# Deeper software pipelining of the one-hot transposes in the edge-product loop, with batched tile-index loads on the tensor engine and the scalar engine's count work split in two

A Trainium2 kernel in raw Bass, reviewed for correctness before it was run.

## The reference

~~~python
import numpy as np
import jax
import jax.numpy as jnp
def _softmax(x, axis=-1):
    return jax.nn.softmax(x, axis=axis)
def _gelu(x):
    return jax.nn.gelu(x, approximate=True)
def _silu(x):
    return jax.nn.silu(x)
def _sigmoid(x):
    return jax.nn.sigmoid(x)
def _layernorm(x, axis=-1, eps=1e-05):
    m = jnp.mean(x, axis=axis, keepdims=True)
    v = jnp.var(x, axis=axis, keepdims=True)
    return (x - m) / jnp.sqrt(v + eps)
def _scatter_add(tgt, idx, src, axis=0):
    return tgt.at[idx].add(src)
def _segment_sum(src, seg, n):
    return jax.ops.segment_sum(src, seg, n)
kernel_name = 'mk_gnn_resnorm_d4_gnn_r32_3aa79d'
def setup_inputs(seed: int=0):
    np.random.seed(seed)
    _w = jnp.asarray
    def _rec_inputs():
        import jax
        import jax.numpy as jnp
        _gk = jax.random.key(seed)
        x = -0.000256 + 0.5003 * jax.random.normal(jax.random.fold_in(_gk, 1), (3125, 64), jnp.float32)
        _s = jax.random.randint(jax.random.fold_in(_gk, 2), (50000,), 0, 3125, jnp.int32)
        _d = jax.random.randint(jax.random.fold_in(_gk, 3), (50000,), 0, 3125, jnp.int32)
        _loop = jnp.arange(3125, dtype=jnp.int32)
        src = jnp.concatenate([_s, _d, _loop])
        dst = jnp.concatenate([_d, _s, _loop])
        _o = jnp.argsort(dst, stable=True)
        src = src[_o]
        dst = dst[_o]
        edge_type_8 = jax.random.randint(jax.random.fold_in(_gk, 13), (103125,), 0, 8, jnp.int32)
        return (x, src, dst, edge_type_8)
    x, src, dst, edge_type_8 = _rec_inputs()
    def _L0_gnn_setup():
        import jax, jax.numpy as jnp
        import numpy as np
        C = 0.01
        EPS = 1e-06
        MIN_NORM = 1e-10
        N_NODES = 50000
        N_EDGES = 12500
        IN_FEAT = 64
        OUT_FEAT = 64
        NUM_RELS = 8
        NUM_HEADS = 4
        SQRT_C = np.sqrt(C).astype(np.float32)
        def project_to_ball(x, c=C):
            norm = jnp.maximum(jnp.linalg.norm(x, axis=-1, keepdims=True), MIN_NORM)
            maxnorm = (1.0 - 1e-05) / np.sqrt(c)
            return jnp.where(norm > maxnorm, x * (maxnorm / norm), x)
        def log_map_zero(x, c=C):
            norm = jnp.maximum(jnp.linalg.norm(x, axis=-1, keepdims=True), MIN_NORM)
            t = jnp.clip(np.sqrt(c) * norm, MIN_NORM, 1.0 - 1e-05)
            return jnp.arctanh(t) * x / t
        def exp_map_zero(v, c=C):
            norm = jnp.maximum(jnp.linalg.norm(v, axis=-1, keepdims=True), MIN_NORM)
            t = np.sqrt(c) * norm
            return jnp.tanh(t) * v / t
        def mobius_add(x, y, c=C):
            xy = jnp.sum(x * y, axis=-1, keepdims=True)
            x2 = jnp.sum(x * x, axis=-1, keepdims=True)
            y2 = jnp.sum(y * y, axis=-1, keepdims=True)
            num = (1.0 + 2.0 * c * xy + c * y2) * x + (1.0 - c * x2) * y
            den = 1.0 + 2.0 * c * xy + c ** 2 * x2 * y2
            return num / jnp.maximum(den, MIN_NORM)
        def leaky_relu(x, slope=0.2):
            return jnp.where(x > 0, x, slope * x)
        key = jax.random.key(seed)
        k1, k2, k3, k4, k5, k6, k7 = jax.random.split(key, 7)
        h = jax.random.normal(k1, (N_NODES, IN_FEAT), dtype=jnp.float32) * 0.5
        h = project_to_ball(h)
        rel_weight = jax.random.normal(k2, (NUM_RELS, NUM_HEADS, IN_FEAT, OUT_FEAT), dtype=jnp.float32) * 0.125
        attn_vec = jax.random.normal(k3, (NUM_RELS, NUM_HEADS, OUT_FEAT), dtype=jnp.float32) * 0.125
        rel_emb = jax.random.normal(k4, (NUM_RELS, IN_FEAT), dtype=jnp.float32) * 0.1
        src = jax.random.randint(k5, (N_EDGES,), 0, N_NODES, dtype=jnp.int32)
        dst = jax.random.randint(k6, (N_EDGES,), 0, N_NODES, dtype=jnp.int32)
        etype = jax.random.randint(k7, (N_EDGES,), 0, NUM_RELS, dtype=jnp.int32)
        return {'h_hyper': h, 'rel_weight': rel_weight, 'attn_vec': attn_vec, 'rel_emb': rel_emb, 'src': src, 'dst': dst, 'etype': etype}
    _L0_gnn_all = _L0_gnn_setup()
    _L0_gnn_in = {k: v for k, v in _L0_gnn_all.items() if k in ('rel_weight', 'attn_vec', 'rel_emb')}
    del _L0_gnn_all
    def _L1_gnn_setup():
        import jax, jax.numpy as jnp
        import numpy as np
        N_NODES = 3125
        N_EDGES = 100000
        D = 64
        key = jax.random.key(seed)
        k1, k2, k3, k4, k5 = jax.random.split(key, 5)
        x = jax.random.normal(k1, (N_NODES, D), dtype=jnp.float32)
        src = jax.random.randint(k2, (N_EDGES,), 0, N_NODES, dtype=jnp.int64)
        dst = jax.random.randint(k3, (N_EDGES,), 0, N_NODES, dtype=jnp.int64)
        W = jax.random.normal(k4, (D, D), dtype=jnp.float32) / np.sqrt(D)
        b = jax.random.normal(k5, (D,), dtype=jnp.float32) * 0.01
        return {'x': x, 'src': src, 'dst': dst, 'W': W, 'b': b}
    _L1_gnn_all = _L1_gnn_setup()
    _L1_gnn_in = {k: v for k, v in _L1_gnn_all.items() if k in ('W', 'b')}
    del _L1_gnn_all
    def _L2_gnn_setup():
        import jax, jax.numpy as jnp
        import numpy as np
        N_NODES = 3125
        N_EDGES = 1250000
        D_FEAT = 64
        UNITS = 64
        key = jax.random.key(seed)
        k1, k2, k3 = jax.random.split(key, 3)
        features = jax.random.normal(k1, (N_NODES, D_FEAT), dtype=jnp.float32)
        edge_index = jax.random.randint(k2, (2, N_EDGES), 0, N_NODES, dtype=jnp.int64)
        weight = jax.random.normal(k3, (D_FEAT, UNITS), dtype=jnp.float32) * (1.0 / np.sqrt(D_FEAT))
        bias = jnp.zeros((UNITS,), dtype=jnp.float32)
        return {'features': features, 'edge_index': edge_index, 'weight': weight, 'bias': bias}
    _L2_gnn_all = _L2_gnn_setup()
    _L2_gnn_in = {k: v for k, v in _L2_gnn_all.items() if k in ('weight', 'bias')}
    del _L2_gnn_all
    def _L3_gnn_setup():
        import jax, jax.numpy as jnp
        import numpy as np
        key = jax.random.key(seed)
        k1, k2, k3 = jax.random.split(key, 3)
        N_SRC, N_DST, E, D = (3125, 3125, 50000, 64)
        h = jax.random.normal(k1, (N_SRC, D), dtype=jnp.float32)
        src_idx = jax.random.randint(k2, (E,), 0, N_SRC, dtype=jnp.int32)
        dst_idx = jax.random.randint(k3, (E,), 0, N_DST, dtype=jnp.int32)
        return {'h': h, 'src_idx': src_idx, 'dst_idx': dst_idx, 'num_src': N_SRC, 'num_dst': N_DST}
    _L3_gnn_all = _L3_gnn_setup()
    _L3_gnn_in = {k: v for k, v in _L3_gnn_all.items() if k in ()}
    del _L3_gnn_all
    return {'x': x, 'src': src, 'dst': dst, 'edge_type_8': edge_type_8, 'L0_gnn_rel_weight': _L0_gnn_in['rel_weight'], 'L0_gnn_attn_vec': _L0_gnn_in['attn_vec'], 'L0_gnn_rel_emb': _L0_gnn_in['rel_emb'], 'L1_gnn_W': _L1_gnn_in['W'], 'L1_gnn_b': _L1_gnn_in['b'], 'L2_gnn_weight': _L2_gnn_in['weight'], 'L2_gnn_bias': _L2_gnn_in['bias']}
def reference(x, src, dst, edge_type_8, L0_gnn_rel_weight, L0_gnn_attn_vec, L0_gnn_rel_emb, L1_gnn_W, L1_gnn_b, L2_gnn_weight, L2_gnn_bias):
    import jax
    import jax.numpy as jnp
    def _L0_gnn_ref(h_hyper, rel_weight, attn_vec, rel_emb, src, dst, etype):
        import jax, jax.numpy as jnp
        import numpy as np
        C = 0.01
        EPS = 1e-06
        MIN_NORM = 1e-10
        N_NODES = 50000
        N_EDGES = 12500
        IN_FEAT = 64
        OUT_FEAT = 64
        NUM_RELS = 8
        NUM_HEADS = 4
        SQRT_C = np.sqrt(C).astype(np.float32)
        def project_to_ball(x, c=C):
            norm = jnp.maximum(jnp.linalg.norm(x, axis=-1, keepdims=True), MIN_NORM)
            maxnorm = (1.0 - 1e-05) / np.sqrt(c)
            return jnp.where(norm > maxnorm, x * (maxnorm / norm), x)
        def log_map_zero(x, c=C):
            norm = jnp.maximum(jnp.linalg.norm(x, axis=-1, keepdims=True), MIN_NORM)
            t = jnp.clip(np.sqrt(c) * norm, MIN_NORM, 1.0 - 1e-05)
            return jnp.arctanh(t) * x / t
        def exp_map_zero(v, c=C):
            norm = jnp.maximum(jnp.linalg.norm(v, axis=-1, keepdims=True), MIN_NORM)
            t = np.sqrt(c) * norm
            return jnp.tanh(t) * v / t
        def mobius_add(x, y, c=C):
            xy = jnp.sum(x * y, axis=-1, keepdims=True)
            x2 = jnp.sum(x * x, axis=-1, keepdims=True)
            y2 = jnp.sum(y * y, axis=-1, keepdims=True)
            num = (1.0 + 2.0 * c * xy + c * y2) * x + (1.0 - c * x2) * y
            den = 1.0 + 2.0 * c * xy + c ** 2 * x2 * y2
            return num / jnp.maximum(den, MIN_NORM)
        def leaky_relu(x, slope=0.2):
            return jnp.where(x > 0, x, slope * x)
        E = src.shape[0]
        N = h_hyper.shape[0]
        R, H, din, dh = rel_weight.shape
        h_t = log_map_zero(h_hyper)
        h_src_t = h_t[src]
        msg_t = jnp.zeros((E, H, dh), dtype=h_hyper.dtype)
        for r in range(R):
            xr = jnp.where((etype == r)[:, None], h_src_t, 0.0)
            msg_t = msg_t + jnp.einsum('ei,hio->eho', xr, rel_weight[r])
        msg_h = exp_map_zero(msg_t)
        diff = mobius_add(h_hyper[src], -h_hyper[dst])
        diff_t = log_map_zero(diff)
        av = attn_vec[etype]
        score = leaky_relu(jnp.einsum('ed,ehd->eh', diff_t, av))
        m = jax.ops.segment_max(score, dst, num_segments=N)
        ex = jnp.exp(score - m[dst])
        denom = jax.ops.segment_sum(ex, dst, num_segments=N)
        alpha = ex / denom[dst]
        nsq = jnp.sum(msg_h * msg_h, axis=-1)
        lam = 2.0 / (1.0 - C * nsq + EPS)
        w = alpha * lam
        num = jax.ops.segment_sum(w[..., None] * msg_h, dst, num_segments=N)
        den = jax.ops.segment_sum(w, dst, num_segments=N) + EPS
        mid = project_to_ball(num / den[..., None])
        agg_t = jnp.mean(log_map_zero(mid), axis=1)
        h_new = exp_map_zero(agg_t)
        return h_new
    def _L1_gnn_ref(x, src, dst, W, b):
        import jax, jax.numpy as jnp
        import numpy as np
        N_NODES = 3125
        N_EDGES = 100000
        D = 64
        n = x.shape[0]
        ones = jnp.ones_like(src, dtype=x.dtype)
        deg_out = jax.ops.segment_sum(ones, src, num_segments=n)
        deg_in = jax.ops.segment_sum(ones, dst, num_segments=n)
        norm_out = jnp.where(deg_out > 0, jax.lax.rsqrt(jnp.maximum(deg_out, 1.0)), 0.0)
        norm_in = jnp.where(deg_in > 0, jax.lax.rsqrt(jnp.maximum(deg_in, 1.0)), 0.0)
        h = x * norm_out[:, None] @ W
        msgs = jnp.take(h, src, axis=0)
        agg = jax.ops.segment_sum(msgs, dst, num_segments=n)
        return agg * norm_in[:, None] + b
    def _L2_gnn_ref(features, edge_index, weight, bias):
        import jax, jax.numpy as jnp
        import numpy as np
        N_NODES = 3125
        N_EDGES = 1250000
        D_FEAT = 64
        UNITS = 64
        num_nodes = features.shape[0]
        row = edge_index[0]
        col = edge_index[1]
        ones = jnp.ones(row.shape[0], dtype=features.dtype)
        degrees = jax.ops.segment_sum(ones, row, num_segments=num_nodes)
        deg_inv_sqrt = jnp.power(degrees, -0.5)
        deg_inv_sqrt = jnp.where(jnp.isfinite(deg_inv_sqrt), deg_inv_sqrt, 0.0)
        w = deg_inv_sqrt[row] * deg_inv_sqrt[col]
        msgs = features[col] * w[:, None]
        propagated = jax.ops.segment_sum(msgs, row, num_segments=num_nodes)
        h = propagated @ weight + bias
        return jax.nn.relu(h)
    def _L3_gnn_ref(h, src_idx, dst_idx, num_src, num_dst):
        import jax, jax.numpy as jnp
        import numpy as np
        ones = jnp.ones(src_idx.shape[0], dtype=h.dtype)
        out_deg = jnp.clip(jax.ops.segment_sum(ones, src_idx, num_segments=num_src), 1.0)
        in_deg = jnp.clip(jax.ops.segment_sum(ones, dst_idx, num_segments=num_dst), 1.0)
        norm_src = out_deg ** (-1.0)
        norm_dst = in_deg ** (-1.0)
        feat_src = h * norm_src[:, None]
        msgs = feat_src[src_idx]
        rst = jax.ops.segment_sum(msgs, dst_idx, num_segments=num_dst)
        return rst * norm_dst[:, None]
    edge_index = jnp.stack([src, dst])
    x = _layernorm(x + _L0_gnn_ref(x, L0_gnn_rel_weight, L0_gnn_attn_vec, L0_gnn_rel_emb, src, dst, edge_type_8), axis=-1)
    x = _layernorm(x + _L1_gnn_ref(x, src, dst, L1_gnn_W, L1_gnn_b), axis=-1)
    x = _layernorm(x + _L2_gnn_ref(x, edge_index, L2_gnn_weight, L2_gnn_bias), axis=-1)
    x = _layernorm(x + _L3_gnn_ref(x, src, dst, 3125, 3125), axis=-1)
    return x
_drawn_inputs = setup_inputs
def setup_inputs(seed=0):
    import zlib
    import numpy as np
    out = dict(_drawn_inputs(seed))
    spreads = {'L2_gnn_bias': (0.0, 0.1)}
    factors = {'L1_gnn_b': 4.939}
    for name, (base, spread) in spreads.items():
        noise = np.random.default_rng([zlib.crc32(name.encode()), seed]).standard_normal(out[name].shape)
        drawn = base * np.exp(spread * noise) if base else spread * noise
        out[name] = jnp.asarray(drawn.astype(out[name].dtype))
    for name, factor in factors.items():
        out[name] = (out[name] * factor).astype(out[name].dtype)
    return out
~~~

## The kernel before

This version passed the check below.

Parts that the change does not touch are left out, as marked.

~~~python
from contextlib import ExitStack
import concourse.bass as bass
from concourse import mybir
P = 128
F32 = mybir.dt.float32
F16 = mybir.dt.float16
BF16 = mybir.dt.bfloat16
I32 = mybir.dt.int32
ALU = mybir.AluOpType
ACT = mybir.ActivationFunctionType
X = mybir.AxisListType.X
N, D = 3125, 64
E = 103125
R, H = 8, 4
NT = -(-N // P)
FULL = N // P
REST = N - FULL * P
NP = NT * P
PAIR = 2 * P
PAIR_ROWS = 408
EP = PAIR_ROWS * PAIR
WIN = 8
WINS = -(-N // WIN)
BLOCKS = EP // P
PI, PC = 108, 4
ITEMS = PI * PC
COLS = 2 * ITEMS
CELLS = NT * WIN
CI, CC = 108, 12
CITEMS = CI * CC
STEP = 3
ROUND = 4 * STEP
SPAN = ROUND + 1
S = 4
STEPS = COLS // S
BODY = 8
# ... lines 37 to 39 left out
NODE = D + 1 + R * H
HEAD = D + 2
MSG = H * HEAD
OUTC = MSG + 1
PAD_DST = 4000.0
C = 0.01
T_MAX = 1.0 - 1e-05
MAXNORM = (1.0 - 1e-05) / 0.1
def wait(eng, sem, value):
    eng.wait_ge(sem, value)
    eng.nop(nofuse=True)
def chain(eng, sem, start=0):
    count = [start]
    def step(ins):
        count[0] += 1
        ins.then_inc(sem, 1)
        eng.wait_ge(sem, count[0])
        return ins
    return step
class Scope:
# ... lines 60 to 65 left out
    def sb(self, name, shape, dt=F32):
        return self.ctx.enter_context(self.nc.sbuf_tensor(f"{self.name}_{name}", shape, dt))
    def ps(self, name, shape, dt=F32):
        return self.ctx.enter_context(self.nc.psum_tensor(f"{self.name}_{name}", shape, dt))
    def sem(self, name):
        return self.ctx.enter_context(self.nc.semaphore(f"{self.name}_{name}"))
# ... lines 72 to 116 left out
def constants(nc, g):
    with Scope(nc, "const") as s:
# ... lines 119 to 121 left out
        def _(pool):
# ... lines 123 to 126 left out
            pool.iota(g.count[:], [[1, P]], base=0, channel_multiplier=0,
                      allow_small_or_imprecise_dtypes=True).then_inc(made, 1)
            pool.iota(g.count_b[:], [[1, 2 * P]], base=0, channel_multiplier=0,
                      allow_small_or_imprecise_dtypes=True).then_inc(made, 1)
        @block.vector
        def _(dve):
# ... lines 133 to 137 left out
def stage_edges(nc, g, src, dst, et):
    with Scope(nc, "stage") as s:
# ... lines 140 to 148 left out
        def _(sp):
# ... lines 150 to 158 left out
            sp.wait_ge(stored, 8 * 16)
def walk(nc, g, s, name, row_len, lanes, cols, tile, tiles, unit):
    lr, lc = 102, EP // row_len // 102
    last = s.sb(f"{name}_last", [lr, lc], I32)
# ... lines 163 to 172 left out
    with Scope(nc, f"{name}_walk") as w:
# ... lines 174 to 176 left out
        def _(sp):
            ends = g.flat_dst.rearrange("(a b n) -> a b n", a=lr, n=row_len)
            sp.dma_start(last[:], ends[:, :, row_len - 1], allow_slow_non_contiguous=True).then_inc(loaded, 16)
        @block.gpsimd
        def _(pool):
            pool.iota(edge[:], [[tile, tiles - 1]], base=tile, channel_multiplier=0,
                      allow_small_or_imprecise_dtypes=True).then_inc(counted, 1)
            pool.iota(number[:], [[lanes, cols]], base=0, channel_multiplier=1,
                      allow_small_or_imprecise_dtypes=True).then_inc(counted, 1)
        @block.tensor
        def _(pe):
# ... lines 188 to 212 left out
def gather_rows(nc, g, name, flats, outs, row_int, lanes, cols, row_len, tile_int, tile_dram):
    with Scope(nc, f"{name}_rows") as w:
# ... lines 215 to 217 left out
        def _(pool):
            for flat, out in zip(flats, outs):
                for c in range(cols):
                    pool.indirect_dma_start(
                        out=out[:, c, :], out_offset=None, in_=flat.rearrange("(r n) -> r n", n=row_len),
                        in_offset=bass.IndirectOffsetOnAxis(ap=row_int[:, c:c + 1], axis=0)).then_inc(landed, 16)
            pool.wait_ge(landed, 16 * len(flats) * cols)
        @block.sync
        def _(sp):
            sp.dma_start(tile_dram[0:lanes * cols].rearrange("(c p) -> p c", p=lanes), tile_int[:],
                         allow_slow_non_contiguous=True).then_inc(stored, 16)
            sp.wait_ge(stored, 16)
def items_layer0(nc, g):
    with Scope(nc, "it0") as s:
# ... lines 232 to 237 left out
        with Scope(nc, "it0b") as q:
# ... lines 239 to 242 left out
            def _(dve):
# ... lines 244 to 257 left out
                for _, col in jobs:
                    for k in range(2):
                        n += 1
                        dve.wait_ge(turn, n)
                        dve.tensor_copy(col[:, 0:COLS].rearrange("p (c i k) -> p c i k", c=PC, k=2)[:, :, :, k],
                                        turned[k][:, :, 0:PI]).then_inc(copied, 1)
                dve.wait_ge(copied, n)
            @block.tensor
            def _(pe):
                pe.wait_ge(ready, 1)
                n = 0
                for arr, _ in jobs:
                    for k in range(2):
                        if n >= 2:
                            pe.wait_ge(copied, n - 1)
                        for c in range(PC):
                            m = pe.transpose(turned[k][:, c, 0:PI], arr[:, c, k * P:(k + 1) * P], g.ident[0:PI, 0:PI])
                        m.then_inc(turn, 1)
                        n += 1
            @block.sync
# ... lines 278 to 284 left out
def node_table(nc, g, attn_vec, xT, factor):
    with Scope(nc, "node") as s:
# ... lines 287 to 298 left out
        def _(sp):
            sp.dma_start(av[:], attn_vec.rearrange("r h d -> (r h) d")).then_inc(loaded, 16)
            sp.wait_ge(table, 1)
            sp.dma_start(g.node_dram.rearrange("(t p) d -> p t d", p=P), g.node[:]).then_inc(stored, 16)
            sp.wait_ge(stored, 16)
        @block.tensor
        def _(pe):
            pe.wait_ge(loaded, 16)
            pe.transpose(pv[0:D, 0:R * H], av[:], g.ident[0:R * H, 0:R * H]).then_inc(turn, 1)
            for n, q in enumerate(groups):
                if n >= 2:
                    pe.wait_ge(turned, n)
                for i in range(q, min(q + 4, NT)):
                    m = pe.transpose(px[n % 2][0:D, i - q, :], g.x[:, i, :], g.ident[:])
                m.then_inc(turn, 1)
            pe.wait_ge(turned, 1 + len(groups))
            for i in range(NT):
                a = i % half * R * H
# ... lines 317 to 322 left out
        def _(dve):
            v = chain(dve, own)
            dve.wait_ge(turn, 1)
            dve.tensor_copy(avT[:], pv[0:D, 0:R * H]).then_inc(turned, 1)
            for n, q in enumerate(groups):
                dve.wait_ge(turn, n + 2)
                k = min(4, NT - q)
                dve.tensor_copy(xT[:, q:q + k, :], px[n % 2][0:D, 0:k, :]).then_inc(turned, 1)
            v(dve.tensor_copy(g.node[:, :, 0:D], g.x[:]))
            v(dve.tensor_tensor(sq[:], g.x[:], g.x[:], ALU.mult))
# ... lines 333 to 407 left out
                v(dve.tensor_copy(row[:, b, :, D:D + 1], lam[:, b].unsqueeze(2)))
                v(dve.tensor_tensor(row[:, b, :, 0:D], pm[b][:], coef[:, b].unsqueeze(2).to_broadcast([P, R * H, D]), ALU.mult))
                dve.sem_inc(row_ready, 1)
def counts_scope(g, s, first_round):
    c = Shared()
    c.first_round = first_round
    c.lane, c.cell = s.sb("lane", [P, 2, STEP, P], BF16), s.sb("cell", [P, 2, STEP, CELLS], BF16)
    c.off = s.sb("off", [P, STEP, P], BF16)
    c.cell_now, c.lane_now = s.sb("cell_now", [P, 2 * ROUND]), s.sb("lane_now", [P, 2 * ROUND])
    c.part = [s.ps(f"counts{k}", [P, 2, 512]) for k in range(2)]
    c.own, c.lane_own, c.lane_ready, c.cell_ready, c.part_ready, c.copied, c.flush_ready, c.flushed = (
        s.sem(n) for n in ("counts_own", "lane_own", "lane_ready", "cell_ready", "counts_ready", "counts_copied",
                           "flush_ready", "flushed"))
    return c
def counts_tensor(pe, c, step, k):
    wait(pe, c.cell_ready, step + 1)
    wait(pe, c.lane_ready, step + 1)
    for j in range(STEP):
        m = pe.matmul(c.part[k][:, j // 2, j % 2 * CELLS:(j % 2 + 1) * CELLS], c.lane[:, k, j, :], c.cell[:, k, j, :],
                      start=True, stop=True)
    m.then_inc(c.part_ready, 1)
def counts_scalar_prime(act, c):
    act.sem_inc(c.copied, 4)
    act.sem_inc(c.flushed, 16)
def counts_scalar(act, g, c, r, k):
    if k == 0:
        act.copy(c.lane_now[:], g.minus_lane_col[:, bass.ds((r * 2 + c.first_round) * ROUND, 2 * ROUND)]).then_inc(c.lane_own, 1)
        act.wait_ge(c.lane_own, 1)
    for j in range(STEP):
        at = k * STEP + j
        m = act.activation(c.off[:, j, :], g.count_b[:, 0:P], ACT.Square, bias=c.lane_now[:, at:at + 1])
    m.then_inc(c.lane_own, 1)
    act.wait_ge(c.lane_own, 2 * k + 2)
    act.activation(c.lane[:, k % 2], c.off[:], ACT.Relu, bias=g.one[:], scale=-1.0).then_inc(c.lane_own, 1)
    act.wait_ge(c.lane_own, 2 * k + 3)
    act.sem_inc(c.lane_ready, 1)
    if k == BODY - 1:
        act.sem_clear(c.lane_own)
    wait(act, c.part_ready, r * BODY + k + 1)
    if k % 4 == 2:
        q = k // 4
        wait(act, c.flushed, r * 32 + 16 * q + 16)
        act.copy(g.windows[:, 1 - q, CELLS:].bitcast(F32), g.zeros[:])
    act.copy(g.got[:, k % 4, 0:2 * CELLS], c.part[k % 2][:, 0, 0:2 * CELLS])
    act.copy(g.got[:, k % 4, 2 * CELLS:], c.part[k % 2][:, 1, 0:CELLS]).then_inc(c.copied, 1)
def counts_sync(sp, g, c, last):
    rounds = CITEMS // ROUND // 2
    def flush(n, q, wait_for):
        wait_for(sp, c.flush_ready, n + 1)
        base = sp.value_load(g.base[0:1, bass.ds(n + c.first_round, 1)], min_val=0, max_val=WINS - 1)
        sp.dma_start(g.matrix_dram[:, bass.ds(base, ROUND), :].rearrange("p w c -> p (w c)"),
                     g.windows[:, q, 0:ROUND * CELLS]).then_inc(c.flushed, 16)
        wait_for(sp, c.flushed, n * 16 + 32)
    with sp.Fori(0, rounds // 2) as r:
        for q in range(2):
            flush(r * 2 + q, q, wait)
    if last:
        flush(rounds, 0, lambda eng, sem, value: eng.wait_ge(sem, value))
def window_starts(nc, g, items):
    return nc.values_load_multi_w_load_instructions(
        g.starts[0:1, items], engines=[mybir.EngineType.DVE], min_val=0, max_val=ROUND * CELLS,
        skip_runtime_bounds_check_because="from one item to the next the window goes up by at most one")[1]
def counts_vector(nc, dve, g, c, r, k, meanwhile=lambda j: None):
    step, q, two, four = r * BODY + k, k // 4, k % 2, k % 4
    if k == 0:
        c.n = 1
        dve.tensor_copy(c.cell_now[:], g.cell_col[:, bass.ds((r * 2 + c.first_round) * ROUND, 2 * ROUND)]).then_inc(c.own, 1)
    if four == 0:
        c.at = window_starts(nc, g, bass.ds((r * 2 + q + c.first_round) * ROUND, ROUND))
    wait(dve, c.copied, step + 3)
    if four == 0:
        c.n += 1
        dve.tensor_copy(g.windows[:, q, 0:CELLS], g.windows[:, 1 - q, bass.ds(c.at[0], CELLS)]).then_inc(c.own, 1)
    for j in range(STEP):
        i = four * STEP + j
        dve.wait_ge(c.own, c.n)
        to = g.windows[:, q, bass.ds(c.at[i], CELLS)] if i else g.windows[:, q, 0:CELLS]
        c.n += 1
        dve.tensor_tensor(to, to, g.got[:, four, j * CELLS:(j + 1) * CELLS], ALU.add).then_inc(c.own, 1)
        at = k * STEP + j
        if j < STEP - 1:
            meanwhile(j)
        m = dve.tensor_scalar(c.cell[:, two, j, :], g.count_b[:, 0:CELLS], c.cell_now[:, at:at + 1], None, ALU.is_equal)
    if four == 3:
        c.n += 1
# ... lines 493 to 498 left out
def counts_vector_last(nc, dve, g, c):
    dve.wait_ge(c.copied, STEPS + 4)
    at = window_starts(nc, g, slice(CITEMS, CITEMS + ROUND))
    dve.tensor_copy(g.windows[:, 0, 0:CELLS], g.windows[:, 1, bass.ds(at[0], CELLS)]).then_inc(c.own, 1)
    for i in range(ROUND):
        dve.wait_ge(c.own, i + 1)
# ... lines 505 to 529 left out
def gathers(pool, out, table, cols, idx, idx_ready, slot_free, landed):
    with pool.Fori(0, STEPS // BODY) as r:
        for k in range(BODY):
            step = r * BODY + k
            for free in slot_free:
                wait(pool, free, step + 1)
            if k % 4 == 0:
                pool.tensor_copy(idx[:, k // 4], cols[:, bass.ds(step * S, 4 * S)]).then_inc(idx_ready, 1)
                wait(pool, idx_ready, r * 2 + k // 4 + 1)
            for j in range(S):
                at = k % 4 * S + j
                pool.indirect_dma_start(
                    out=out[:, k % 4, j, :], out_offset=None, in_=table[:, :],
                    in_offset=bass.IndirectOffsetOnAxis(ap=idx[:, k // 4, at:at + 1], axis=0)).then_inc(landed[k % 4], 16)
def edge_products(nc, g, a):
    with Scope(nc, "prod") as s:
        idx = s.sb("idx", [P, 2, 4 * S], I32)
        xs = s.sb("xs", [P, 4, S, NODE])
        oh = s.sb("oh", [P, 2, S, P], BF16)
        ohT = s.sb("ohT", [P, 2, S, P])
        rel = s.sb("rel", [P, 2, S, R])
        prod = s.sb("prod", [P, 2, S, D])
        ws, wd = s.sb("ws", [P, 2, S, R * H]), s.sb("wd", [P, 2, S, R * H])
        turned = [s.ps(f"turned{k}", [P, S, P], BF16) for k in range(2)]
        xd = [s.ps(f"xd{k}", [P, S, P]) for k in range(2)]
        landed = [s.sem(f"landed{k}") for k in range(4)]
        idx_ready, slot_free, oh_ready, turn, ohT_ready, xd_ready, sq_taken, own, primed = (
            s.sem(n) for n in ("idx_ready", "slot_free", "oh_ready", "turn", "ohT_ready", "xd_ready", "sq_taken", "own",
                               "primed"))
        tiles = s.sb("tiles", [1, ITEMS + 2], I32)
        c = counts_scope(g, s, 0)
        block = s.block()
        OWN = 8
        @block.sync
        def _(sp):
            sp.dma_start(tiles[:, 0:ITEMS], g.tile0_dram[0:ITEMS].rearrange("(a n) -> a n", a=1)).then_inc(primed, 16)
            sp.wait_ge(primed, 17)
            counts_sync(sp, g, c, False)
        @block.gpsimd
        def _(pool):
            gathers(pool, xs, g.node_dram, g.src_col, idx, idx_ready, (slot_free, sq_taken), landed)
        @block.tensor
        def _(pe):
            pe.wait_ge(primed, 17)
            def targets(step, slot, wait_for):
                wait_for(pe, oh_ready, step + 1)
                for j in range(S):
                    m = pe.transpose(turned[slot][:, j, :], oh[:, slot, j, :], g.ident_b[:])
                m.then_inc(turn, 1)
                wait_for(pe, ohT_ready, step + 1)
                for j in range(2):
                    tile = pe.value_load(tiles[0:1, bass.ds(step * 2 + j, 1)], min_val=0, max_val=NT - 1)
                    for h in range(2):
                        m = pe.matmul(xd[slot][:, 2 * j + h, 0:NODE], ohT[:, slot, 2 * j + h, :],
                                      g.node[:, bass.ds(tile, 1), :].rearrange("p a d -> p (a d)"), start=True, stop=True)
                m.then_inc(xd_ready, 1)
            targets(0, 0, lambda eng, sem, value: eng.wait_ge(sem, value))
            with pe.Fori(0, STEPS // 2) as r:
                for k in range(2):
                    targets(r * 2 + k + 1, 1 - k, wait)
                    counts_tensor(pe, c, r * 2 + k, k)
        @block.scalar
        def _(act):
            counts_scalar_prime(act, c)
            act.sem_inc(sq_taken, 4)
            act.wait_ge(turn, 1)
            act.copy(ohT[:, 0], turned[0][:]).then_inc(ohT_ready, 1)
            with act.Fori(0, STEPS // BODY) as r:
                for k in range(BODY):
                    step = r * BODY + k
                    two = (k + 1) % 2
                    wait(act, turn, step + 2)
                    act.copy(ohT[:, two], turned[two][:]).then_inc(ohT_ready, 1)
                    wait(act, landed[k % 4], r * 128 + (k // 4) * 64 + 64)
                    act.copy(a.s2[:, bass.ds(step * S, S)], xs[:, k % 4, :, D]).then_inc(sq_taken, 1)
                    counts_scalar(act, g, c, r, k)
        @block.vector
        def _(dve):
            def one_hot(slot, cols):
                dve.tensor_tensor(oh[:, slot], g.count[:].unsqueeze(1).to_broadcast([P, S, P]),
                                  g.lane_col[:, cols].unsqueeze(2).to_broadcast([P, S, P]), ALU.is_equal).then_inc(oh_ready, 1)
            dve.memset(tiles[:, ITEMS:], 0).then_inc(primed, 1)
            dve.sem_inc(slot_free, 4)
            one_hot(0, slice(0, S))
            with dve.Fori(0, STEPS // BODY) as r:
                for k in range(BODY):
                    step = r * BODY + k
                    two, four = k % 2, k % 4
                    base = k * OWN
                    cols = bass.ds(step * S, S)
                    one_hot(1 - two, bass.ds(step * S + S, S))
                    dve.tensor_tensor(rel[:, two], g.count[:, 0:R].unsqueeze(1).to_broadcast([P, S, R]),
                                      g.et_col[:, cols].unsqueeze(2).to_broadcast([P, S, R]), ALU.is_equal).then_inc(own, 1)
                    counts_vector(nc, dve, g, c, r, k)
                    wait(dve, landed[four], r * 128 + (k // 4) * 64 + 64)
                    dve.wait_ge(own, base + 1)
                    picked = rel[:, two].unsqueeze(3).to_broadcast([P, S, R, H])
                    dve.tensor_tensor(ws[:, two].rearrange("p j (r h) -> p j r h", r=R),
                                      xs[:, four, :, D + 1:NODE].rearrange("p j (r h) -> p j r h", r=R), picked,
                                      ALU.mult).then_inc(own, 1)
                    wait(dve, xd_ready, step + 1)
                    dve.tensor_tensor(prod[:, two], xd[two][:, :, 0:D], xs[:, four, :, 0:D], ALU.mult).then_inc(own, 1)
                    dve.tensor_tensor(wd[:, two].rearrange("p j (r h) -> p j r h", r=R),
                                      xd[two][:, :, D + 1:NODE].rearrange("p j (r h) -> p j r h", r=R), picked,
                                      ALU.mult).then_inc(own, 1)
                    dve.wait_ge(own, base + 2)
                    dve.tensor_reduce(a.ps[:, cols, :], ws[:, two].rearrange("p j (r h) -> p j h r", r=R), X,
                                      ALU.add).then_inc(own, 1)
                    dve.wait_ge(own, base + 3)
                    dve.tensor_reduce(a.gram[:, cols], prod[:, two], X, ALU.add).then_inc(own, 1)
                    dve.wait_ge(own, base + 4)
                    dve.tensor_reduce(a.pd[:, cols, :], wd[:, two].rearrange("p j (r h) -> p j h r", r=R), X,
                                      ALU.add).then_inc(own, 1)
                    dve.tensor_copy(a.d2[:, cols], xd[two][:, :, D]).then_inc(own, 1)
                    dve.wait_ge(own, base + 8)
                    dve.sem_inc(slot_free, 1)
                dve.sem_clear(own)
                dve.sem_clear(c.own)
def edge_weights(nc, g, a):
    with Scope(nc, "wts") as s:
        w0, w1, w2, w3 = (s.sb(n, [P, COLS]) for n in ("w0", "w1", "w2", "w3"))
        own, n2_ready, norm_ready, ratio_ready, log_ready = (
            s.sem(n) for n in ("own", "n2_ready", "norm_ready", "ratio_ready", "log_ready"))
# ... lines 653 to 658 left out
        def _(dve):
# ... lines 660 to 668 left out
            v(dve.tensor_tensor(w1[:], w1[:], w3[:], ALU.mult))
            v(dve.tensor_tensor(a.ps[:], a.ps[:], w0[:].unsqueeze(2).to_broadcast([P, COLS, H]), ALU.mult))
            v(dve.tensor_tensor(a.pd[:], a.pd[:], w1[:].unsqueeze(2).to_broadcast([P, COLS, H]), ALU.mult))
            v(dve.tensor_tensor(a.ps[:], a.ps[:], a.pd[:], ALU.subtract))
            v(dve.scalar_tensor_tensor(w2[:], G, -2.0, w0[:], ALU.mult, ALU.mult))
# ... lines 674 to 683 left out
    SEQ = 8 * P
    BIG = -1e30
    with Scope(nc, "scan") as s:
# ... lines 687 to 704 left out
        def _(pe):
            n = 0
            for h in range(H):
                for q in range(0, 8, 4):
                    if n >= 2:
                        pe.wait_ge(taken, n - 1)
                    for m in range(q, q + 4):
                        last = pe.transpose(turned[n % 2][0:PI, m - q, :], a.ps[:, m::8, h], g.ident[:])
                    last.then_inc(turn, 1)
                    n += 1
            for d in range(2):
# ... lines 716 to 738 left out
        def _(dve):
            v = chain(dve, own)
            n = 0
            for h in range(H):
                for q in range(0, 8, 4):
                    dve.wait_ge(turn, n + 1)
                    dve.tensor_copy(sc[:, h, q * P:(q + 4) * P].rearrange("p (m e) -> p m e", m=4), turned[n % 2][0:PI]).then_inc(taken, 1)
                    n += 1
            dve.wait_ge(taken, n)
# ... lines 748 to 774 left out
            for h in range(H):
                for q in range(0, 8, 4):
                    dve.wait_ge(back, n + 1)
                    out = g.ex[:].rearrange("p (q m) h -> p m q h", m=8)[:, q:q + 4, :, h]
                    dve.tensor_copy(out, turned[n % 2][:, :, 0:PI]).then_inc(backed, 1)
                    n += 1
            dve.wait_ge(backed, n)
def edge_sums(nc, g):
    with Scope(nc, "sums") as s:
        SLOTS = 4
        idx = s.sb("idx", [P, 2, SLOTS * S], I32)
        msg = s.sb("msg", [P, SLOTS, S, MSG])
        val = s.sb("val", [P, 2, S, OUTC])
        oh = s.sb("oh", [P, 2, S, P])
        part = [s.ps(f"part{k}", [P, 2, 512]) for k in range(2)]
        tiles = s.sb("tiles", [1, ITEMS + 4], I32)
        landed = [s.sem(f"landed{k}") for k in range(SLOTS)]
        idx_ready, val_ready, part_ready, primed, own, cleared = (
            s.sem(n) for n in ("idx_ready", "val_ready", "part_ready", "primed", "own", "cleared"))
        c = counts_scope(g, s, CITEMS // ROUND // 2)
        block = s.block()
        @block.sync
        def _(sp):
            sp.wait_ge(cleared, 1)
            sp.dma_start(tiles[:, 4:], g.tile0_dram[0:ITEMS].rearrange("(a n) -> a n", a=1)).then_inc(primed, 16)
            sp.wait_ge(primed, 16)
            counts_sync(sp, g, c, True)
        @block.scalar
        def _(act):
            counts_scalar_prime(act, c)
            with act.Fori(0, STEPS // BODY) as r:
                for k in range(BODY):
                    counts_scalar(act, g, c, r, k)
        @block.gpsimd
        def _(pool):
            gathers(pool, msg, g.msg_dram, g.msg_col, idx, idx_ready, (val_ready,), landed)
        @block.tensor
        def _(pe):
            with pe.Fori(0, STEPS // 2) as r:
                for k in range(2):
                    wait(pe, val_ready, r * 2 + k + SLOTS + 1)
                    for j in range(2):
                        for h in range(2):
                            m = pe.matmul(part[k][:, j, 0:OUTC], oh[:, k, 2 * j + h, :], val[:, k, 2 * j + h, :],
                                          start=(h == 0), stop=(h == 1))
                    m.then_inc(part_ready, 1)
                    counts_tensor(pe, c, r * 2 + k, k)
        @block.vector
        def _(dve):
            def tiles_of(items):
                return nc.values_load_multi_w_load_instructions(
                    tiles[0:1, items], engines=[mybir.EngineType.DVE], min_val=0, max_val=NT - 1,
                    skip_runtime_bounds_check_because="an item's tile is a count of NT - 1 comparisons")[1]
            def add(part, at, j, before):
                if before:
                    dve.wait_ge(own, before)
                to = g.sums[:, bass.ds(at[j], 1), :].rearrange("p a c -> p (a c)")
                dve.tensor_tensor(to, to, part[:, j, 0:OUTC], ALU.add).then_inc(own, 1)
            dve.memset(tiles[:, 0:4], 0).then_inc(cleared, 1)
            dve.memset(g.sums[:], 0.0)
            dve.memset(val[:, :, :, MSG:OUTC], 1.0)
# ... lines 836 to 842 left out
            with dve.Fori(0, STEPS // BODY) as r:
                for k in range(BODY):
                    step = r * BODY + k
                    cols = bass.ds(step * S, S)
                    h = k % 2
                    if k % 4 == 0:
                        at = tiles_of(bass.ds((r * BODY + k) * 2, 8))
                    wait(dve, part_ready, step + 1)
                    dve.tensor_tensor(oh[:, h], g.count[:].unsqueeze(1).to_broadcast([P, S, P]),
                                      g.lane_col[:, cols].unsqueeze(2).to_broadcast([P, S, P]), ALU.is_equal)
                    at2 = at[2 * (k % 4):2 * (k % 4) + 2]
                    counts_vector(nc, dve, g, c, r, k, lambda j: add(part[h], at2, j, 2 * k + j))
                    wait(dve, landed[k % 4], r * 128 + (k // 4) * 64 + 64)
                    dve.tensor_tensor(val[:, h, :, 0:MSG].rearrange("p j (h c) -> p j h c", h=H),
                                      msg[:, k % 4].rearrange("p j (h c) -> p j h c", h=H),
# ... lines 858 to 867 left out
def finish_layer0(nc, g):
    with Scope(nc, "fin0") as s:
        TH = NT * H
# ... lines 871 to 927 left out
def items_matrix(nc, g):
    with Scope(nc, "cmi") as q:
# ... lines 930 to 946 left out
        def _(dve):
# ... lines 948 to 966 left out
            for col in (g.minus_lane_col, g.cell_col):
                for c in range(0, CC, 4):
                    n += 1
                    dve.wait_ge(turn, n)
                    dve.tensor_copy(col[:, c * CI:(c + 4) * CI].rearrange("p (c i) -> p c i", c=4),
                                    turned[(n - 1) % 2][:, :, 0:CI]).then_inc(copied, 1)
            dve.wait_ge(loaded, 16)
            dve.wait_ge(copied, n)
# ... lines 975 to 981 left out
        def _(pe):
            pe.wait_ge(ready, 1)
            n = 0
            for arr in jobs:
                for c in range(0, CC, 4):
                    if n >= 2:
                        pe.wait_ge(copied, n - 1)
                    for j in range(4):
                        m = pe.transpose(turned[n % 2][:, j, 0:CI], arr[:, c + j, :], g.ident[0:CI, 0:CI])
                    m.then_inc(turn, 1)
                    n += 1
def out_degrees(nc, g):
    with Scope(nc, "deg") as s:
# ... lines 995 to 998 left out
        BY_VECTOR = 13
# ... lines 1000 to 1018 left out
def graph_layer(nc, g, name, pre, reverse, scale_in, scale_out, w_dram, b_dram, relu, out=None):
    with Scope(nc, name) as s:
# ... lines 1021 to 1057 left out
        def _(act):
            if reverse:
                n = 0
                for i in range(NT):
                    for q in jgroups:
                        k = min(8, NT - q)
                        act.wait_ge(flip_turn, n + 1)
                        act.copy(flip[:, n % 2, 0:k, :], pt[n % 2][:, 0:k, :]).then_inc(flipped, 1)
                        n += 1
            layer_norm_scalar(act, st, var_ready, root_ready, 1)
        def times_w_tensor(pe, src):
            pe.wait_ge(loaded, 32)
            pe.wait_ge(ready, 1)
            for n, q in enumerate(groups):
# ... lines 1072 to 1074 left out
                for i in range(k):
                    m = pe.transpose(px[0:D, i, :], src[:, q + i, :], g.ident[:])
                m.then_inc(turn, 1)
                pe.wait_ge(turned, n + 1)
                for i in range(k):
                    m = pe.matmul(pw[:, i, :], xT[:, i, :], w[:], start=True, stop=True)
                m.then_inc(turn, 1)
        def times_w_vector(dve, out):
            for n, q in enumerate(groups):
                k = min(4, NT - q)
                dve.wait_ge(turn, 2 * n + 1)
                dve.tensor_copy(xT[:, 0:k, :], px[0:D, 0:k, :]).then_inc(turned, 1)
                dve.wait_ge(turn, 2 * n + 2)
                dve.tensor_copy(out[:, q:q + k, :], pw[:, 0:k, :]).then_inc(multiplied, 1)
            dve.wait_ge(multiplied, len(groups))
# ... lines 1090 to 1127 left out
        def _(dve):
# ... lines 1129 to 1153 left out
            layer_norm_vector(v, dve, g.x[:], agg[:], st, var_ready, root_ready, 1)
            if out is not None:
                dve.sem_inc(stored, 1)
class Shared:
    pass
def build(nc, x, src, dst, edge_type_8, rel_weight, attn_vec, rel_emb, W1, b1, W2, b2, out):
    g = Shared()
    g.x_in = x
    dram = lambda name, shape, dt=F32: nc.dram_tensor(name, shape, dt).ap()
    g.flat_src, g.flat_dst, g.flat_et = (dram(n, [EP], I32) for n in ("flat_src", "flat_dst", "flat_et"))
    g.key_dram = dram("keys", [ITEMS * PAIR + 2])
    g.node_dram = dram("node_table", [NP, NODE])
    g.msg_dram = dram("message_table", [NP * R, MSG])
    g.matrix_dram = dram("matrix", [P, WINS - 1 + ROUND, CELLS], F16)
    g.tile0_dram, g.tile1_dram = dram("tiles0", [ITEMS], I32), dram("tiles1", [CITEMS], I32)
    with Scope(nc, "g") as s:
        g.ident, g.ident_b, g.ident_h = s.sb("ident", [P, P]), s.sb("ident_b", [P, P], BF16), s.sb("ident_h", [P, P], F16)
        g.count, g.one, g.ones_b = s.sb("count", [P, P]), s.sb("one", [P, 1]), s.sb("ones_b", [P, P], BF16)
        g.count_b = s.sb("count_b", [P, 2 * P], BF16)
        g.x = s.sb("x", [P, NT, D])
        g.deg_in = s.sb("deg_in", [P, NT])
        g.per_deg, g.root_deg = s.sb("per_deg", [P, 2, NT]), s.sb("root_deg", [P, 2, NT])
        constants(nc, g)
        stage_edges(nc, g, src, dst, edge_type_8)
        items = Scope(nc, "items")
        g.minus_lane_col, g.cell_col = items.sb("minus_lane_col", [P, CITEMS]), items.sb("cell_col", [P, CITEMS])
        g.starts, g.base = items.sb("starts", [1, CITEMS + ROUND], I32), items.sb("base", [1, CITEMS // ROUND + 1], I32)
        g.windows, g.got = items.sb("windows", [P, 2, SPAN * CELLS], F16), items.sb("got", [P, 4, STEP * CELLS], F16)
        g.zeros = items.sb("zeros", [P, ROUND * CELLS // 2])
        items_matrix(nc, g)
        with Scope(nc, "l0") as l0:
            g.src_col, g.msg_col = (l0.sb(n, [P, COLS], I32) for n in ("src_col", "msg_col"))
            g.lane_col, g.et_col = l0.sb("lane_col", [P, COLS + 4]), l0.sb("et_col", [P, COLS])
            items_layer0(nc, g)
            g.ex = l0.sb("ex", [P, COLS, H])
            with Scope(nc, "l0n") as n0:
                g.node = n0.sb("node", [P, NT, NODE])
                with Scope(nc, "l0t") as t0:
                    xT, factor = t0.sb("xT", [D, NT, P]), t0.sb("factor", [P, NT])
                    node_table(nc, g, attn_vec, xT, factor)
                    message_table(nc, g, rel_weight, xT, factor)
                with Scope(nc, "l0a") as a0:
                    a = Shared()
                    a.s2, a.d2, a.gram = (a0.sb(n, [P, COLS]) for n in ("s2", "d2", "gram"))
                    a.ps, a.pd = a0.sb("ps", [P, COLS, H]), a0.sb("pd", [P, COLS, H])
                    edge_products(nc, g, a)
                    edge_weights(nc, g, a)
            g.sums = l0.sb("sums", [P, NT, OUTC])
            edge_sums(nc, g)
            finish_layer0(nc, g)
        items.__exit__(None, None, None)
        with Scope(nc, "m") as m:
            g.st = m.sb("st", [P, 2, NT])
            g.matrix = m.sb("matrix", [P, NP, NT], F16)
            load_matrix(nc, g)
            out_degrees(nc, g)
            deg_out, deg_in = 0, 1
            graph_layer(nc, g, "conv1", True, False, g.root_deg[:, deg_out], g.root_deg[:, deg_in], W1, b1, False)
            graph_layer(nc, g, "conv2", False, True, g.root_deg[:, deg_out], g.root_deg[:, deg_out], W2, b2, True)
            graph_layer(nc, g, "mean3", False, False, g.per_deg[:, deg_out], g.per_deg[:, deg_in], None, None, False, out)
_INS = ["x", "src", "dst", "edge_type_8", "L0_gnn_rel_weight", "L0_gnn_attn_vec", "L0_gnn_rel_emb", "L1_gnn_W",
        "L1_gnn_b", "L2_gnn_weight", "L2_gnn_bias"]
def kernel(**inputs):
    import numpy as _np
    import concourse.bacc as _bacc
    from concourse import mybir as _mybir
    from concourse.bass_utils import run_bass_kernel_spmd as _run
    nc = _bacc.Bacc("TRN2", target_bir_lowering=False, num_devices=1)
    arrays, args = {}, []
    for name in _INS:
        a = _np.ascontiguousarray(inputs[name])
        arrays[f"in_{name}"] = a
        args.append(nc.dram_tensor(f"in_{name}", a.shape, _mybir.dt.from_np(a.dtype), kind="ExternalInput").ap())
    args.append(nc.dram_tensor("out_0", (N, D), F32, kind="ExternalOutput").ap())
    build(nc, *args)
    r = _run(nc, [arrays], core_ids=[0])
    return r.results[0]["out_0"]
~~~

## The change

The edge-product loop should stop making TensorE wait on a round trip through ScalarE within one step. One-hots are built two steps ahead, so TensorE turns the one-hots of step + 2, then multiplies the already copied `ohT` of step + 1, then does the counts of the current step. The four tile numbers of a two-step trip are loaded together at its head, without runtime bounds checks. On ScalarE the lane preparation becomes `lanes_scalar` and runs before the wait for the transposes, so it fills time that was idle.

~~~diff
--- before.py
+++ after.py
@@ -428,9 +428,9 @@
     m.then_inc(c.part_ready, 1)
 def counts_scalar_prime(act, c):
     act.sem_inc(c.copied, 4)
     act.sem_inc(c.flushed, 16)
-def counts_scalar(act, g, c, r, k):
+def lanes_scalar(act, g, c, r, k):
     if k == 0:
         act.copy(c.lane_now[:], g.minus_lane_col[:, bass.ds((r * 2 + c.first_round) * ROUND, 2 * ROUND)]).then_inc(c.lane_own, 1)
         act.wait_ge(c.lane_own, 1)
     for j in range(STEP):
@@ -442,8 +442,9 @@
     act.wait_ge(c.lane_own, 2 * k + 3)
     act.sem_inc(c.lane_ready, 1)
     if k == BODY - 1:
         act.sem_clear(c.lane_own)
+def counts_scalar(act, g, c, r, k):
     wait(act, c.part_ready, r * BODY + k + 1)
     if k % 4 == 2:
         q = k // 4
         wait(act, c.flushed, r * 32 + 16 * q + 16)
@@ -570,36 +571,49 @@
             gathers(pool, xs, g.node_dram, g.src_col, idx, idx_ready, (slot_free, sq_taken), landed)
         @block.tensor
         def _(pe):
             pe.wait_ge(primed, 17)
-            def targets(step, slot, wait_for):
-                wait_for(pe, oh_ready, step + 1)
+            def turn_one_hots(slot):
                 for j in range(S):
                     m = pe.transpose(turned[slot][:, j, :], oh[:, slot, j, :], g.ident_b[:])
                 m.then_inc(turn, 1)
-                wait_for(pe, ohT_ready, step + 1)
+            def targets(slot, at):
                 for j in range(2):
-                    tile = pe.value_load(tiles[0:1, bass.ds(step * 2 + j, 1)], min_val=0, max_val=NT - 1)
                     for h in range(2):
                         m = pe.matmul(xd[slot][:, 2 * j + h, 0:NODE], ohT[:, slot, 2 * j + h, :],
-                                      g.node[:, bass.ds(tile, 1), :].rearrange("p a d -> p (a d)"), start=True, stop=True)
+                                      g.node[:, bass.ds(at[j], 1), :].rearrange("p a d -> p (a d)"), start=True, stop=True)
                 m.then_inc(xd_ready, 1)
-            targets(0, 0, lambda eng, sem, value: eng.wait_ge(sem, value))
+            def tiles_of(items):
+                return nc.values_load_multi_w_load_instructions(
+                    tiles[0:1, items], engines=[mybir.EngineType.PE], min_val=0, max_val=NT - 1,
+                    skip_runtime_bounds_check_because="an item's tile is a count of NT - 1 comparisons")[1]
+            for k in range(2):
+                pe.wait_ge(oh_ready, k + 1)
+                turn_one_hots(k)
+            pe.wait_ge(ohT_ready, 1)
+            targets(0, tiles_of(slice(0, 2)))
             with pe.Fori(0, STEPS // 2) as r:
+                at = tiles_of(bass.ds(r * 4 + 2, 4))
                 for k in range(2):
-                    targets(r * 2 + k + 1, 1 - k, wait)
-                    counts_tensor(pe, c, r * 2 + k, k)
+                    step = r * 2 + k
+                    wait(pe, oh_ready, step + 3)
+                    turn_one_hots(k)
+                    wait(pe, ohT_ready, step + 2)
+                    targets(1 - k, at[2 * k:2 * k + 2])
+                    counts_tensor(pe, c, step, k)
         @block.scalar
         def _(act):
             counts_scalar_prime(act, c)
             act.sem_inc(sq_taken, 4)
-            act.wait_ge(turn, 1)
-            act.copy(ohT[:, 0], turned[0][:]).then_inc(ohT_ready, 1)
+            for k in range(2):
+                act.wait_ge(turn, k + 1)
+                act.copy(ohT[:, k], turned[k][:]).then_inc(ohT_ready, 1)
             with act.Fori(0, STEPS // BODY) as r:
                 for k in range(BODY):
                     step = r * BODY + k
-                    two = (k + 1) % 2
-                    wait(act, turn, step + 2)
+                    two = k % 2
+                    lanes_scalar(act, g, c, r, k)
+                    wait(act, turn, step + 3)
                     act.copy(ohT[:, two], turned[two][:]).then_inc(ohT_ready, 1)
                     wait(act, landed[k % 4], r * 128 + (k // 4) * 64 + 64)
                     act.copy(a.s2[:, bass.ds(step * S, S)], xs[:, k % 4, :, D]).then_inc(sq_taken, 1)
                     counts_scalar(act, g, c, r, k)
@@ -609,16 +623,17 @@
                 dve.tensor_tensor(oh[:, slot], g.count[:].unsqueeze(1).to_broadcast([P, S, P]),
                                   g.lane_col[:, cols].unsqueeze(2).to_broadcast([P, S, P]), ALU.is_equal).then_inc(oh_ready, 1)
             dve.memset(tiles[:, ITEMS:], 0).then_inc(primed, 1)
             dve.sem_inc(slot_free, 4)
-            one_hot(0, slice(0, S))
+            for k in range(2):
+                one_hot(k, slice(k * S, (k + 1) * S))
             with dve.Fori(0, STEPS // BODY) as r:
                 for k in range(BODY):
                     step = r * BODY + k
                     two, four = k % 2, k % 4
                     base = k * OWN
                     cols = bass.ds(step * S, S)
-                    one_hot(1 - two, bass.ds(step * S + S, S))
+                    one_hot(two, bass.ds(step * S + 2 * S, S))
                     dve.tensor_tensor(rel[:, two], g.count[:, 0:R].unsqueeze(1).to_broadcast([P, S, R]),
                                       g.et_col[:, cols].unsqueeze(2).to_broadcast([P, S, R]), ALU.is_equal).then_inc(own, 1)
                     counts_vector(nc, dve, g, c, r, k)
                     wait(dve, landed[four], r * 128 + (k // 4) * 64 + 64)
@@ -803,8 +818,9 @@
         def _(act):
             counts_scalar_prime(act, c)
             with act.Fori(0, STEPS // BODY) as r:
                 for k in range(BODY):
+                    lanes_scalar(act, g, c, r, k)
                     counts_scalar(act, g, c, r, k)
         @block.gpsimd
         def _(pool):
             gathers(pool, msg, g.msg_dram, g.msg_col, idx, idx_ready, (val_ready,), landed)
@@ -1182,9 +1198,9 @@
         g.zeros = items.sb("zeros", [P, ROUND * CELLS // 2])
         items_matrix(nc, g)
         with Scope(nc, "l0") as l0:
             g.src_col, g.msg_col = (l0.sb(n, [P, COLS], I32) for n in ("src_col", "msg_col"))
-            g.lane_col, g.et_col = l0.sb("lane_col", [P, COLS + 4]), l0.sb("et_col", [P, COLS])
+            g.lane_col, g.et_col = l0.sb("lane_col", [P, COLS + 2 * S]), l0.sb("et_col", [P, COLS])
             items_layer0(nc, g)
             g.ex = l0.sb("ex", [P, COLS, H])
             with Scope(nc, "l0n") as n0:
                 g.node = n0.sb("node", [P, NT, NODE])
~~~

## The check

The check is the build for the chip, then a run in the instruction-level simulator with its race detector on. The run must end, and the outputs must be finite and agree with the reference within bounds. The ways it can end:

A. it passes
B. a data race: two accesses to the same memory (SBUF, PSUM or DRAM) that nothing orders, a PSUM bank conflict among them
C. a semaphore race: a wait that different increments can meet, or an increment or clear that is not ordered with a wait and can change what the wait sees
D. deadlock or hang: instructions wait on each other for ever, whether the build finds the cycle, the simulator stops, or the run times out
E. NaN or inf turns up in an output or on the way
F. wrong values: finite, but they differ from the reference by more than the check allows
G. a read of memory that was never written or still holds another tile's data, or an access out of bounds
H. the build refuses the kernel: no space, an operand or instruction that the hardware rules do not allow, or a check of the builder such as low-precision accumulation
I. the chip stops the program with an error

## The review, before the run

**Semaphore counts in `edge_products` (STEPS = 216).**
- `oh_ready` gets 2 + 216 = 218 increments, and PE's last wait is `step + 3` = 218.
- `turn` gets 218, and ACT's last wait is 218.
- `ohT_ready` gets 218, and PE's last wait is `step + 2` = 217.
- `xd_ready` gets 1 + 216 = 217, and DVE's last wait is 216.
- No wait lacks its increment. A step-by-step trace finds no cycle: PE at step p needs DVE's one-hot of step p and ACT's copy of step p-1.

**`turned` (PSUM).** PE rewrites `turned[k]` with index p+2 at step p. At step p-1 it waited `ohT_ready >= p+1`, so ACT's copy of index p is done. Step 0 is covered by `pe.wait_ge(ohT_ready, 1)`.

PE may now write one slot while ACT reads the other, which the old order excluded. Each slot is 1 KiB of bf16. With one bank per slot the total is 2 + 2 (`xd`) + 4 (`counts`) = 8 banks, which fits. If the allocator packs both slots into one bank, this becomes a bank conflict.

**`ohT`.** ACT writes index p+2 after `turn >= p+3`. That transpose follows `targets` of index p in PE order. Safe, step 0 included.

**`xd`.** PE writes index p+1 over p-1 after `oh_ready >= p+3`. DVE issues that one-hot only after `dve.wait_ge(own, base + 8)` of step p-1, so the reads are finished. Safe.

**`oh` (two slots).** DVE at step p runs `one_hot(two, bass.ds(step * S + 2 * S, S))` and overwrites index p with index p+2. PE's transposes of index p must be finished first.
- For p >= 2, DVE waited `xd_ready >= p` in step p-1. PE's `targets` of index p-1 follow the transposes of index p, so the order holds.
- For p = 1, `xd_ready >= 1` comes from the prologue `targets(0, ...)`, issued after both prologue transposes. It holds.
- For p = 0 there is nothing. DVE runs the prologue `one_hot(0)` and `one_hot(1)`, enters its own `Fori`, and its first instruction is `one_hot(0)` for columns 8 to 11. The first DVE wait on another engine is `wait(dve, c.copied, step + 3)` inside `counts_vector`, which comes later; `copied` is already primed with 4, so it would not help anyway.

PE cannot read index 0 before `pe.wait_ge(primed, 17)`, which includes a DMA of about 2 µs, and `oh_ready >= 1`. Three 512-element VectorE operations take roughly 2 µs. The third write therefore lands near or before PE's read of `oh[:, 0]`, and no semaphore orders the two.

The old code filled slot 1 at step 0 and reached slot 0 only at step 1, after `xd_ready >= 1`. The deeper prologue removed that cover. The two DVE writes to `oh[:, 0]` also have no wait between them. If the overlap went unreported, step 0 would use step 2's one-hots and the values would be wrong.

**Tile numbers.** `tiles_of(bass.ds(r * 4 + 2, 4))` ends at 430 + 4 = 434 = ITEMS + 2, in bounds. The tail is zeroed and `primed` is awaited before the first load. The call form is already used on DVE.

**`lane_col`.** The last one-hot reads columns 868 to 871 of 872. The fill of the tail is not shown. A `COLS:` slice would cover the wider tail, a fixed four-column slice would not.

**`lanes_scalar` and `counts_scalar`.** `c.lane[:, k % 2]` is rewritten after the previous step's `part_ready` wait, so step p-2's matmuls are done. `lane_own` still clears after its last wait. `c.part` stays ordered through `copied`, then `cell_ready`. In `edge_sums` the two halves run back to back in the old order.

**Numerics.** The arithmetic is unchanged.

The least trustworthy place is the first in-loop `one_hot` against the prologue transpose of `oh[:, 0]`.

A 0.05, B 0.81, C 0.02, D 0.02, E 0.01, F 0.05, G 0.02, H 0.02, I 0.00

Forecast: B

## The result

The version failed with a data race.

~~~text
RaceCondition: Single-core race (core 0)
WRITE(prod_oh) without proper synchronization with prior op WRITE(prod_oh) which is DVE instruction #439, but this WRITE is only synchronized with DVE instructions through #437.
Prior Instruction I-2549 : DVE TensorTensor out=[dt.bfloat16@prod_oh_set:[[1024, 128], [1, 512]]] in=[dt.float32@g_count_set:[[128, 128], [0, 4], [1, 128]], dt.float32@l0_lane_col_set:[[872, 128], [1, 4], [0, 128]]] op=AluOpType.is_equal  update:S[prod_oh_ready]++1
Current Instruction I-2556 : DVE TensorTensor out=[dt.bfloat16@prod_oh_set:[[1024, 128], [1, 512]]] in=[dt.float32@g_count_set:[[128, 128], [0, 4], [1, 128]], dt.float32@l0_lane_col_set:R[DVE_tmp_2565][[872, 128], [1, 4], [0, 128]]] op=AluOpType.is_equal  update:S[prod_oh_ready]++1
~~~

## The repair

A later version passed the same check. Against the failing version:

~~~diff
--- before.py
+++ after.py
@@ -620,18 +620,19 @@
         @block.vector
         def _(dve):
             def one_hot(slot, cols):
                 dve.tensor_tensor(oh[:, slot], g.count[:].unsqueeze(1).to_broadcast([P, S, P]),
                                   g.lane_col[:, cols].unsqueeze(2).to_broadcast([P, S, P]), ALU.is_equal).then_inc(oh_ready, 1)
             dve.memset(tiles[:, ITEMS:], 0).then_inc(primed, 1)
             dve.sem_inc(slot_free, 4)
             for k in range(2):
                 one_hot(k, slice(k * S, (k + 1) * S))
+            dve.wait_ge(turn, 1)
             with dve.Fori(0, STEPS // BODY) as r:
                 for k in range(BODY):
                     step = r * BODY + k
                     two, four = k % 2, k % 4
                     base = k * OWN
                     cols = bass.ds(step * S, S)
                     one_hot(two, bass.ds(step * S + 2 * S, S))
                     dve.tensor_tensor(rel[:, two], g.count[:, 0:R].unsqueeze(1).to_broadcast([P, S, R]),
                                       g.et_col[:, cols].unsqueeze(2).to_broadcast([P, S, R]), ALU.is_equal).then_inc(own, 1)
~~~

## Why

The fault lies between the new prologue and the first instruction of the VectorE loop. The prologue now fills both slots of `oh`: `one_hot(k, slice(k * S, (k + 1) * S))` for k = 0 and 1. The loop then opens with `one_hot(two, bass.ds(step * S + 2 * S, S))`. At step 0 `two` is 0, so this writes slot 0 again.

The tool's two instructions match this pair. The prior one reads `l0_lane_col` at a fixed place, as only the prologue calls do. The current one reads it through the register `R[DVE_tmp_2565]`, as only the loop call does. Both print the same output pattern with no offset, which fits slot 0. In the prologue slot 0 is written only by k = 0, and the loop first writes it at its first k, on the first trip.

VectorE waits for nothing between the two writes. The prologue write increments only `oh_ready`. VectorE never waits on `oh_ready`, and before the loop's first instruction it waits on nothing that follows from it. The detector therefore finds the engine "only synchronized with DVE instructions through #437", while the earlier write is #439. Which instructions carry #437 and #438 is not shown.

The earlier version had only `one_hot(0, slice(0, S))` in the prologue, and at step 0 it wrote slot 1. It reached slot 0 at step 1, after `wait(dve, xd_ready, step + 1)` at step 0 had passed with the value 1. That increment came from `targets(0, ...)`, which began by waiting on `oh_ready` and turning slot 0, so the write and its readers were ordered. Building two steps ahead moved the rewrite of slot 0 in front of that wait.

The same gap leaves a second pair unordered: TensorE's prologue transposes read `oh[:, 0]`, and the loop's first one-hot may overwrite it. The tool stopped at the write-write pair, so a report of this second one is not run.

The repair adds one line, `dve.wait_ge(turn, 1)`, before the loop. TensorE raises `turn` to 1 on the last of the four transposes of slot 0, after `pe.wait_ge(oh_ready, k + 1)` with k = 0. `turn` at 1 therefore means that the prologue write to slot 0 has finished and its transposes have read it. Both pairs are closed, so this is a cure and not a silenced report.

The line cannot close a cycle. TensorE needs `primed` at 17 and `oh_ready` at 1 first, and VectorE has issued its part of both before the new wait. The first loop write to slot 1, at step 1, needs no such line. `xd_ready` at 1, awaited in step 0, comes after `turn_one_hots(1)` in TensorE's order.

The rest of the change has nothing to do with the fault: the split into `lanes_scalar` and `counts_scalar`, the batched `tiles_of` loads, and the wider `lane_col`. The repair leaves all of it as it was and passes.

## On a chip

Harm is possible, chiefly through the read: nothing in the code stops the loop's first one-hot from replacing slot 0 before TensorE has turned it, and step 0 would then select its destination rows with step 2's one-hots. Whether the timing lets that happen is not run. The reported write-write pair is less likely to do harm by itself, since another VectorE operation lies between the two; for two consecutive VectorE operations without a semaphore, the Trainium skill's VectorE page reports stale reads, which one intervening operation removed, and reports no lost writes.

## The review in hindsight

The review was right, and the deciding step was to check the reuse of `oh` trip by trip instead of trusting the steady state. It covered p >= 2 and p = 1 with `xd_ready`, then wrote "For p = 0 there is nothing." It also ruled out the one wait that looks like cover, `wait(dve, c.copied, step + 3)`, because that wait comes later and its semaphore is primed.

It put TensorE's read against VectorE's write first, and mentioned the reported pair in one sentence: "The two DVE writes to `oh[:, 0]` also have no wait between them." Both come from the same missing wait, so the letter holds, but the detector named the second.

One sentence is too firm. "If the overlap went unreported, step 0 would use step 2's one-hots and the values would be wrong" depends on timing that the review itself could only call "near or before".

Its doubt about PSUM packing rested on the allocator's placement, which is not shown, and its doubt about the fill of the `lane_col` tail on lines that are left out; the repaired version passes with both unchanged.

## What to carry to other kernels

When a pipeline is made one step deeper over the same number of slots, check the first loop trip apart from the steady state. A wait that protects every later reuse may come after the first one.
For each slot that the prologue fills, name the wait that stands between that fill and the first rewrite in the loop, even when both are issued by the same engine.
Here the wait on `turn` orders the rewrite after both the reader and the earlier write, because TensorE is the slot's one reader and waits on `oh_ready` before it reads. Check both conditions before relying on such a wait elsewhere.
